# A change to a kernel

A Trainium2 kernel in raw Bass. Each change is traced through the code before it is run; then its result is given, and at the end why.

## The inputs

The reference program's inputs, by name, type and shape:

~~~text
L0_attn_query: float32 [32, 256, 128]
L0_attn_W_qkv: float32 [384, 128]
L0_attn_b_qkv: float32 [384]
L0_attn_W_out: float32 [128, 128]
L0_attn_b_out: float32 [128]
L0_attn_quantum_weights: float32 [4, 8, 8]
L0_attn_photonic_phases: float32 [16, 128]
L0_attn_entanglement_gates: float32 [3, 8, 4]
L0_attn_superposition_logits: float32 [4]
L0_ffn_w_gate: int32 [384, 128]
L0_ffn_w_up: int32 [384, 128]
L0_ffn_w_down: int32 [128, 384]
L1_attn_Wq: float32 [128, 128]
L1_attn_Wk: float32 [128, 128]
L1_attn_Wv: float32 [128, 128]
L1_attn_Wo: float32 [128, 128]
L1_ffn_Wg: float32 [8, 128]
L1_ffn_W1: float32 [8, 128, 512]
L1_ffn_b1: float32 [8, 512]
L1_ffn_W2: float32 [8, 512, 128]
L1_ffn_b2: float32 [8, 128]
~~~

## The kernel

This version passes the check below. Parts that the changes do not touch are left out, as marked.

~~~python
from contextlib import ExitStack
import concourse.bass as bass
from concourse import mybir
F32 = mybir.dt.float32
BF16 = mybir.dt.bfloat16
U32 = mybir.dt.uint32
I32 = mybir.dt.int32
ALU = mybir.AluOpType
ACT = mybir.ActivationFunctionType
AX = mybir.AxisListType.X
P = 128
T = 2
E = 128
NH, HD = 8, 16
NC = 4
# ... lines 16 to 21 left out
NX, CAP, FF = 8, 64, 512
NF = FF // P
GRP = 8
# ... lines 25 to 38 left out
POOL_ORDER = "B1C1A1C1D1B1C1A2C1A4"
ACT_ORDER = "B3D1B1A1C2B1D1B1C1B1A1B2D1B10A1C1B6A1B4A1B1C1B13"
PE_ORDER = "D1B4D2B1A2B1D1B1D1B2C2B1C1B3C1B2C1B5C1B2C1B1C1B4C1B2C1B6"
DVE_ORDER = "C1B1C1B1C1A1B1C1A1C1B1C1D1A1C1D1C1B1A1B2C1B2D1B1D1C1D1C1D1B1C1B1C1B1C1B1C1B1D1C5D2A1C3B1A2B1D1C1B1A1B1A2C1A1C1B1A1D1A1C1A1C1A1D1B1A2C2A2B2A1C1"
def build(nc, A, out):
    x_in = A["L0_attn_query"]
    B = x_in.shape[0]
    ROWS = min(P, B * NX)
    HALVES = B * NX // ROWS
    NG = B // GRP
    assert B % GRP == 0 and ROWS * HALVES == B * NX
    ctx = ExitStack()
    with ctx:
        def sb(name, shape, dt=F32):
            return ctx.enter_context(nc.sbuf_tensor(name, shape, dt))
# ... lines 54 to 56 left out
        def S(name):
            if name not in sems:
                sems[name] = ctx.enter_context(nc.semaphore(name))
            return sems[name]
        arena = sb("arena", [P, ARENA])
        def carver():
            at = [0]
            def carve(name, shape, dt=F32):
                n = 1
                for s in shape[1:]:
                    n *= s
                words = n if dt != BF16 else n // 2
                a = arena[0:shape[0], at[0]:at[0] + words]
                at[0] += words
                assert at[0] <= ARENA, (name, at[0])
                if dt != F32:
                    a = a.bitcast(dt)
                names = "abcde"[:len(shape) - 1]
                return a if len(shape) == 2 else a.rearrange(
                    f"p ({' '.join(names)}) -> p {' '.join(names)}", **dict(zip(names, shape[1:])))
# ... lines 77 to 82 stand in the diff
        w_gate_t = sb("w_gate_t", [P, HID])
        w_up_t = sb("w_up_t", [P, HID])
        w_down_t = sb("w_down_t", [P, NCH, E])
        w_l1 = sb("w_l1", [P, 3 * E])
        w_o = sb("w_o", [P, E])
        w_route_t = sb("w_route_t", [P, NX])
        w1 = sb("w1", [P, NX, FF])
        w2 = sb("w2", [P, NX, NF, E])
        b1 = sb("b1", [P, NX, NF])
        b2_row = sb("b2_row", [1, NX * E])
        row = sb("row", [1, 632])
        rows = sb("rows", [P, 632])
        ones_row = sb("ones_row", [1, P])
        ident = sb("ident", [P, P])
        ident_b = sb("ident_b", [P, P], BF16)
        mask_qk = sb("mask_qk", [P, 2, P], BF16)
        head_rows = sb("head_rows", [P, H1N])
        q_scale = sb("q_scale", [P, 4])
# ... lines 101 to 106 stand in the diff
        sup_w = sb("sup_w", [P, NC])
        ph_v = rows[:, 0:16]
        gates_v = rows[:, 16:112].rearrange("p (l i k) -> p l i k", l=DEPTH, i=NH)
        qw_v = rows[:, 112:116]
        sl_v = rows[:, 116:120]
# ... lines 112 to 119 stand in the diff
        rstd_a = first("rstd_a", [P, T])
        xn_a = first("xn_a", [P, T, E])
        xnt_a = first("xnt_a", [P, T * P])
        qkv = first("qkv", [P, T, 3 * E])
# ... lines 124 to 130 stand in the diff
        gate_sq = first("gate_sq", [P, 2, 4, GW])
        gate_m = first("gate_m", [P, 4, GW])
        gate_p = first("gate_p", [P, 2, 4, GW])
        gate_r = first("gate_r", [P, 2, 4, GW])
        k_both = first("k_both", [P, T, E])
        q_dif = first("q_dif", [P, T, E])
        q_both = first("q_both", [P, T, E])
# ... lines 138 to 143 left out
        probs = first("probs", [P, NC * T * NH, NH])
        z_sum = first("z_sum", [P, NC * T * NH])
        z_inv = first("z_inv", [P, NC * T * NH])
# ... lines 147 to 152 stand in the diff
        rstd_b = first("rstd_b", [P, T])
        xn_b = sb("xn_b", [P, T, E])
        xnt_b = first("xnt_b", [P, T * P])
        x2 = first("x2", [P, T, E])
# ... lines 157 to 160 left out
        xn_d = sb("xn_d", [P, T, E])
        xnt_d = first("xnt_d", [P, T * P])
        x3 = sb("x3", [P, T, E])
# ... lines 164 to 167 left out
        v_one = sb("v_one", [P, T, H1N, 32])
# ... lines 169 to 176 left out
        o_n = first("o_n", [P, T, E])
        o_t = first("o_t", [P, T * P])
        r_max = first("r_max", [P, T])
        r_off = first("r_off", [P, T, NX])
        r_exp = first("r_exp", [P, T, NX])
# ... lines 182 to 203 stand in the diff
        raw_route = start("raw_route", [P, 128])[0:NX, :]
        raw_gate = start("raw_gate", [P, 384])
        raw_up = start("raw_up", [P, 384])
# ... lines 207 to 209 left out
        scaled_down = start("scaled_down", [P, 384])
        ang = start("ang", [P, 836])
        turns = start("turns", [P, 836])
# ... lines 213 to 224 stand in the diff
        pd = psum("pd", [P, 4, 512])
        def chain(sem, steps):
            n = [0]
            def link(eng, b, ins):
                n[0] += 1
                k = n[0]
                ins.then_inc(S(sem), 1)
                yield
                eng.wait_ge(S(sem), b * steps + k)
            return link, n
        def setup_sync(sp):
            def load(dst, src, name="w_in"):
                sp.dma_start(dst, src, allow_slow_non_contiguous=True).then_inc(S(name), 16)
            flat = lambda a, n: A[n].rearrange(a)
            load(row[:, 0:16], flat("a b -> (a b)", "L0_attn_photonic_phases")[0:15 * 129 + 1:129].rearrange("(o n) -> o n", o=1), "row_in")
            load(row[:, 16:112], flat("a b c -> (a b c)", "L0_attn_entanglement_gates").rearrange("(o n) -> o n", o=1), "row_in")
# ... lines 241 to 255 left out
        def setup_scalar_dma(act):
            act.dma_start(w1[:, :, :], A["L1_ffn_W1"].rearrange("e h f -> h e f")).then_inc(S("experts_in"), 16)
            act.dma_start(w2[:, :, :, :], A["L1_ffn_W2"].rearrange("e (c p) h -> p e c h", p=P)).then_inc(S("experts_in"), 16)
            with nc.allow_non_contiguous_dma("4096 single words, once"):
                act.dma_start(b1[:, :, :], A["L1_ffn_b1"].rearrange("e (c p) -> p e c", p=P)).then_inc(S("experts_in"), 16)
            act.dma_start(b2_row[:, :], A["L1_ffn_b2"].rearrange("(o e) h -> o (e h)", o=1)).then_inc(S("experts_in"), 16)
        EXPERTS_IN = 4 * 16
        def setup_gpsimd(g):
            def step(ins):
                ins.then_inc(S("pool_setup"), 1)
            step(g.memset(ident[:, :], 0.0))
            step(g.memset(ident_b[:, :], 0.0))
            step(g.memset(mask_qk[:, :, :], 0.0))
            step(g.memset(neg_half[:, :], -0.5))
            g.wait_ge(S("pool_setup"), 4)
            for m in (ident, ident_b):
                step(g.affine_select(out=m[:, :], in_=m[:, :], compare_op=ALU.not_equal, fill=1.0, base=0,
# ... lines 273 to 280 stand in the diff
                n[0] += 1
                ins.then_inc(S("dve_setup"), 1)
                v.wait_ge(S("dve_setup"), n[0])
            link(v.memset(ones_row[:, :], 1.0))
            v.memset(tiny[:, :], 1e-12).then_inc(S("ones_ready"), 1)
            v.memset(v_one[:, :, :, :], 0.0).then_inc(S("ones_ready"), 1)
            v.memset(state[:, 1, :, :, :], 0.0).then_inc(S("ones_ready"), 1)
# ... lines 288 to 290 left out
            v.wait_ge(S("pool_setup"), POOL_SETUP)
            link(v.tensor_reduce(head_rows[:, :], ident[:, :].rearrange("p (h d) -> p h d", d=DK), AX, ALU.add))
            link(v.tensor_reduce(q_scale[:, :], head_rows[:, :].rearrange("p (g r) -> p r g", r=4), AX, ALU.add))
            link(v.tensor_scalar(q_scale[:, :], q_scale[:, :], -float(DK) ** -0.5, None, ALU.mult))
# ... lines 295 to 340 left out
            v.tensor_scalar(scaled_down, raw_down.bitcast(I32), 0.5 / 127.0, None, ALU.mult).then_inc(S("w_scaled"), 1)
# ... lines 342 to 356 left out
        def setup_tensor(pe):
# ... lines 358 to 360 left out
            pe.matmul(pa[:, 1, 0:128], ones_row[:, :], row[:, 504:632], start=True, stop=True).then_inc(S("rows_ps"), 1)
            pe.wait_ge(S("pool_setup"), POOL_SETUP)
# ... lines 363 to 370 left out
            pe.transpose(pc[:, 0:NX], raw_route, ident[0:NX, 0:NX]).then_inc(S("w_turned"), 1)
            pe.wait_ge(S("setup_done"), 1)
        heads = lambda a, n=NH: a.rearrange("p (i d) -> p i d", d=HD)
        def norm_apply(v, src, mv, rstd, dst, done):
            for t in range(T):
                v.tensor_scalar(dst[:, t, :], src[:, t, :], mv[:, t, 0:1], rstd[:, t:t + 1],
                                ALU.subtract, ALU.mult).then_inc(S(done), 1)
# ... lines 378 to 381 left out
        def vector_a(v, b):
# ... lines 383 to 397 left out
            v.tensor_scalar(var_a[:, :], mv_a[:, :, 1], EPS, None, ALU.add).then_inc(S("a_var"), 1)
# ... lines 399 to 403 left out
            v.tensor_tensor(qkv[:, :, :], pa[:, :, 0:384], bqkv_v.unsqueeze(1).broadcast_to([P, T, 384]),
                            ALU.add).then_inc(S("a_qkvb"), 1)
# ... lines 406 to 416 left out
            v.tensor_tensor(state[:, 0, :, :, :].rearrange("p t k (i d) -> p t (k i) d", d=HD), q4[:, :, 0:16, :],
                            rn[:, :, 0:16].unsqueeze(3).broadcast_to([P, T, 16, HD]), ALU.mult).then_inc(S("a_state"), 1)
# ... lines 419 to 428 left out
            v.tensor_tensor(st[:, 0, :, 0:GW], nxt, gate_p[:, 0, :, :], ALU.add).then_inc(S("a_state"), 1)
# ... lines 430 to 449 left out
            v.tensor_tensor(v_enc[:, :, :].rearrange("p t (i d) -> p t i d", d=HD), q4[:, :, 16:24, :],
                            rn[:, :, 16:24].unsqueeze(3).broadcast_to([P, T, 8, HD]), ALU.mult).then_inc(S("a_venc"), 1)
            assert count_a[0] == DVE_A_STEPS, count_a[0]
            yield
        def vector_c(v, b):
# ... lines 455 to 459 left out
            v.tensor_tensor(q_both[:, :, :], qr, qi, ALU.add).then_inc(S("a_pre"), 1)
# ... lines 461 to 489 left out
            v.tensor_tensor(probs[:, :, :], probs[:, :, :], z_inv[:, :].unsqueeze(2).broadcast_to([P, NC * T * NH, NH]),
                            ALU.mult).then_inc(S("a_probs"), 1)
            yield
            v.wait_ge(S("a_amps"), b + 1)
            for t in range(T):
                for c in range(NC):
# ... lines 496 to 498 left out
                    if k not in ON_POOL:
                        if k >= NWP:
                            v.wait_ge(S("a_wsum"), 8 * b + k - NWP + 1)
# ... lines 502 to 512 left out
            v.tensor_tensor(x1[:, :, :], x0[:, :, :], pa[:, :, 0:128], ALU.add).then_inc(S("x1_ready"), 1)
# ... lines 514 to 528 left out
        def vector_clip(v, b, t):
            v.wait_ge(S("a_mag"), 2 * b + t + 1)
            yield from link_c(v, b, v.tensor_scalar(mag[:, t, :], mag[:, t, :], 1e-6, 1.0, ALU.max, ALU.min))
            v.scalar_tensor_tensor(clipped[:, t, :].bitcast(U32), pa[:, t, :].bitcast(U32), SIGN,
                                   mag[:, t, :].bitcast(U32), ALU.bitwise_and, ALU.bitwise_or).then_inc(S("a_clip"), 1)
        def gpsimd_a(g, b):
# ... lines 535 to 544 left out
            for l in range(1, DEPTH):
                g.wait_ge(S("a_state"), 3 * b + 1 + l)
                for c in range(2):
                    ins = g.tensor_tensor(gate_r[:, c, :, :], st[:, 1 - c, :, HD:E],
# ... lines 549 to 554 left out
        def gpsimd_c(g, b):
# ... lines 556 to 597 left out
        def tensor_a(pe, b):
            pe.wait_ge(S("a_xn"), 2 * b + 2)
            for t in range(T):
                mm = pe.transpose(pa[:, t, 384:512], xn_a[:, t, :], ident[:, :])
# ... lines 602 to 604 left out
            for t in range(T):
                mm = pe.matmul(pa[:, t, 0:384], xnt_a[:, t * P:t * P + P], w_qkv_t[:, :], start=True, stop=True)
            mm.then_inc(S("a_qkv"), 1)
            yield
        def tensor_c(pe, b):
            for t in range(T):
                for c in range(NC):
# ... lines 612 to 620 left out
                    for j in range(NH):
                        mm = pe.matmul(pa[:, t, c * P:c * P + P], wprod[:, k % NWP, j * 128:j * 128 + 128], ident[:, :],
                                       start=(j == 0), stop=(j == NH - 1))
                    mm.then_inc(S("a_wsum"), 1)
            for t in range(T):
# ... lines 626 to 629 left out
                for c in range(NC):
                    mm = pe.matmul(o, clipped[:, t, c * P:c * P + P], w_out_t[:, c, :], start=False, stop=(c == NC - 1))
# ... lines 632 to 651 left out
        def vector_b(v, b):
# ... lines 653 to 657 left out
            for c in range(NCH):
# ... lines 659 to 662 left out
                v.tensor_tensor(hid_t[:, c, :], tanh_g[:, c, :], pd[:, c, 256:512], ALU.mult).then_inc(S("b_hid"), 1)
# ... lines 664 to 670 left out
            for n in range(NPAIR):
# ... lines 672 to 676 left out
                v.tensor_reduce(n_max[:, 1, 2 * n:2 * n + 2], pd[:, s, 128:384], AX, ALU.min).then_inc(S("b_m"), 1)
            assert count_b[0] == DVE_B_STEPS, count_b[0]
            yield
        def vector_d(v, b):
# ... lines 681 to 686 left out
            v.tensor_tensor(o_n[:, :, :].rearrange("p t (a c d) -> p c (t a) d", c=2, d=DK), o9[:, :, :, 0:DK],
                            inv.unsqueeze(3).broadcast_to([P, 2, H1N, DK]), ALU.mult).then_inc(S("b_on"), 1)
            yield
            v.wait_ge(S("b_attn"), b + 1)
            v.wait_ge(S("x3_gone"), 16 * b + 1)
            v.tensor_tensor(x3[:, :, :], x2[:, :, :], pd[:, 3, 256:512].rearrange("p (t n) -> p t n", t=T),
                            ALU.add).then_inc(S("x3_ready"), 1)
# ... lines 694 to 707 left out
            v.tensor_scalar(var_d[:, :], mv_d[:, :, 1], EPS, None, ALU.add).then_inc(S("d_var"), 1)
            yield
            v.wait_ge(S("d_rstd"), b + 1)
            v.wait_ge(S("xn4_gone"), 16 * b + 1)
# ... lines 712 to 722 left out
            v.tensor_tensor(gate_p_all[:, :, bass.ds(b * NX, NX)], r_exp[:, :, :],
                            r_inv[:, :].unsqueeze(2).broadcast_to([P, T, NX]), ALU.mult).then_inc(S("b_gate"), 1)
            assert count_d[0] == DVE_D_STEPS, count_d[0]
            yield
        def gpsimd_b(g, b):
# ... lines 728 to 731 left out
        def gpsimd_d(g, b):
# ... lines 733 to 735 left out
        def scalar_xnt(act, b, n):
            act.wait_ge(S("b_xnt"), 2 * b + n + 1)
            act.activation(xnt_b[:, :], pc[:, 0:256], ACT.Copy).then_inc(S("b_xnts"), 1)
        def scalar_b(act, b):
            scalar_xnt(act, b, 0)
            for c in range(NCH):
                yield
                act.wait_ge(S("b_gu"), 3 * b + c + 1)
                act.activation(tanh_g[:, c, :], pd[:, c, 0:256], ACT.Tanh, scale=0.5).then_inc(S("b_tanh"), 1)
# ... lines 745 to 749 left out
            for r in SEQ[0::4]:
                act.activation(q_m[:, r, :], pb[:, 0:256], ACT.Identity, scale=q_scale[:, r:r + 1]).then_inc(S("b_qk"), 1)
# ... lines 752 to 756 left out
            def exponents(s):
                n = s // 2
                bank = pd[:, 2 * (n % 2) + s % 2, :]
# ... lines 760 to 767 left out
            def turned(s):
# ... lines 769 to 771 left out
                act.activation(p_t[:, s % 8, :], pb[:, 0:384], ACT.Copy).then_inc(S("b_pt"), 1)
# ... lines 773 to 784 left out
            act.activation(o_raw[:, :], pc[:, :], ACT.Copy).then_inc(S("b_oraw"), 1)
            yield
        def scalar_d(act, b):
            act.wait_ge(S("b_ot"), b + 1)
            act.activation(o_t[:, :], pd[:, 3, 0:256], ACT.Copy).then_inc(S("b_ots"), 1)
            yield
            act.wait_ge(S("d_xnt"), b + 1)
            act.activation(xnt_d[:, :], pd[:, 3, 0:256], ACT.Copy).then_inc(S("d_xnts"), 1)
# ... lines 793 to 796 left out
        def tensor_xnt(pe, b, n):
# ... lines 798 to 801 left out
            pe.transpose(pc[:, 128:256], xn_b[:, 1, :], ident[:, :]).then_inc(S("b_xnt"), 1)
            yield
            pe.wait_ge(S("b_xnts"), 2 * b + n + 1)
        def tensor_b(pe, b):
# ... lines 806 to 814 left out
            for t in range(T):
                for c in range(NCH):
                    mm = pe.matmul(pc[:, 256 + t * P:384 + t * P], hid_t[:, c, t * P:t * P + P], w_down_t[:, c, :],
                                   start=(c == 0), stop=(c == NCH - 1))
            mm.then_inc(S("b_ffn"), 1)
# ... lines 820 to 823 left out
            for t in range(T):
                mm = pe.matmul(pc[:, 256 + t * P:384 + t * P], xnt_b[:, t * P:t * P + P], w_l1[:, 256:384], start=True, stop=True)
            mm.then_inc(S("b_qkv"), 1)
            def on_diagonal(o):
                return o.rearrange("p (a n) -> p a n", n=P)[:, 0:3:2, :]
            def scores(n):
# ... lines 830 to 841 left out
                for (g, r), o in heads_of:
                    rows_of = slice(32 * g, 32 * g + 32)
                    mm = pe.matmul(o[:, 128:384], q_m[rows_of, r, P:2 * P], k_t[rows_of, :], start=False, stop=True,
                                   skip_group_check=True)
                mm.then_inc(S("b_s"), 1)
            def turn(s):
# ... lines 848 to 850 left out
                for j in range(3):
                    mm = pe.transpose(pb[:, j * P:j * P + P], p_raw[:, s % 3, j * P:j * P + P], ident[:, :])
                mm.then_inc(S("b_p_read"), 1)
            def values(q):
                if q == 0:
                    pe.wait_ge(S("b_v"), b + 1)
                pe.wait_ge(S("b_pt"), H1N * b + 4 * q + 4)
                strips = [(SEQ[4 * q + j], p_t[:, (4 * q + j) % 8, :], pc[32 * j:32 * j + 32, q // 2 * 256:q // 2 * 256 + 256])
                          for j in range(4)]
                for h, p, o in strips:
                    pe.matmul(o, v_one[:, 0, h, :], p[:, 0:256], start=(q % 2 == 0), stop=False, skip_group_check=True)
                for h, p, o in strips:
                    mm = pe.matmul(o[:, 128:256], v_one[:, 1, h, :], p[:, 256:384], start=False, stop=(q % 2 == 1),
                                   skip_group_check=True)
                mm.then_inc(S("b_pv"), 1)
# ... lines 866 to 881 left out
        def tensor_d(pe, b):
            pe.wait_ge(S("b_oraw"), b + 1)
            for k in range(2 * T):
                mm = pe.transpose(pd[:, 3, k * P:k * P + P], o_raw[:, k * P:k * P + P], ident[:, :])
            mm.then_inc(S("b_o9"), 1)
# ... lines 887 to 889 left out
            pe.transpose(pd[:, 3, 128:256], o_n[:, 1, :], ident[:, :]).then_inc(S("b_ot"), 1)
            yield
            pe.wait_ge(S("b_ots"), b + 1)
            for t in range(T):
                mm = pe.matmul(pd[:, 3, 256 + t * P:384 + t * P], o_t[:, t * P:t * P + P], w_o[:, :], start=True, stop=True)
            mm.then_inc(S("b_attn"), 1)
            yield
            pe.wait_ge(S("d_xn"), 2 * b + 2)
            for t in range(T):
                mm = pe.transpose(pd[:, 3, t * P:t * P + P], xn_d[:, t, :], ident[:, :])
            mm.then_inc(S("d_xnt"), 1)
            yield
            pe.wait_ge(S("d_xnts"), b + 1)
            for t in range(T):
                mm = pe.matmul(pd[:, 3, 256 + t * NX:256 + t * NX + NX], xnt_d[:, t * P:t * P + P], w_route_t[:, :],
                               start=True, stop=True)
            mm.then_inc(S("b_logits"), 1)
            yield
        tiles = lambda a: a.rearrange("(t p) e -> p t e", p=P)
        def load_x(sp, b):
            if not (isinstance(b, int) and b == 0):
                sp.wait_ge(S("a_xn"), 2 * b)
            sp.dma_start(x_land[:, :, :], tiles(x_in[b])).then_inc(S("x_in"), 16)
        def load_x0(sp, b):
            if not (isinstance(b, int) and b == 0):
                sp.wait_ge(S("x1_ready"), b)
            sp.dma_start(x0[:, :, :], tiles(x_in[b])).then_inc(S("x0_in"), 16)
        def sync_d(sp, b):
            sp.wait_ge(S("x3_ready"), b + 1)
# ... lines 919 to 986 stand in the diff
        def store_out(sp, g, m):
# ... lines 988 to 1030 stand in the diff
                v.wait_ge(S(f"out_gone_{m % 2}"), 16 * (NM // 2 * g + m // 2) + 1)
                for b, bank in enumerate(banks(m)):
# ... lines 1033 to 1048 stand in the diff
                    if f == 0 and e >= 2:
# ... lines 1050 to 1066 stand in the diff
                        pe.wait_ge(S("c_gelu"), NX * NF * g + NF * (e - 1) + f + 1)
                    pe.matmul(pd[:, f, :], w1[:, e, f * P:f * P + P], x_sel[:, e, :, :].rearrange("p b s -> p (b s)"),
                              start=True, stop=True).then_inc(S("c_h"), 1)
            def down(e):
# ... lines 1071 to 1076 stand in the diff
                        mm = pe.matmul(o, h_act[:, e % 2, f, m * P:m * P + P], w2[:, e, f, :], start=(f == 0), stop=(f == NF - 1))
                mm.then_inc(S("c_y"), 1)
            for e in range(NX + 1):
                if e < NX:
# ... lines 1081 to 1097 stand in the diff
        def together(eng, stages, at, order):
            run = {s: stages[s](eng, at[s]) for s in at}
            for s in pieces_of(order):
# ... lines 1101 to 1106 stand in the diff
            together(eng, stages, {"A": 2, "C": 1, "B": 0}, order)
# ... lines 1108 to 1115 stand in the diff
            setup_sync(sp)
            load_x(sp, 0)
            load_x(sp, 1)
            load_x0(sp, 0)
# ... lines 1120 to 1122 left out
            load_x0(sp, 2)
            with sp.Fori(3, B - 1) as b:
                load_x(sp, b + 1)
                sync_d(sp, b - 3)
# ... lines 1127 to 1166 stand in the diff
            setup_vector(v)
            for name in ("x3_gone", "xn4_gone"):
                v.sem_inc(S(name), 1)
# ... lines 1170 to 1178 stand in the diff
        "L0_attn_superposition_logits", "L0_ffn_w_gate", "L0_ffn_w_up", "L0_ffn_w_down",
        "L1_attn_Wq", "L1_attn_Wk", "L1_attn_Wv", "L1_attn_Wo",
        "L1_ffn_Wg", "L1_ffn_W1", "L1_ffn_b1", "L1_ffn_W2", "L1_ffn_b2"]
def kernel(**inputs):
# ... lines 1183 to 1188 left out
    for name in _INS:
        a = _np.ascontiguousarray(inputs[name])
        arrays[f"in_{name}"] = a
        args[name] = nc.dram_tensor(f"in_{name}", a.shape, _mybir.dt.from_np(a.dtype), kind="ExternalInput").ap()
# ... lines 1193 to 1197 left out
~~~

## The check

Each version is built for the chip and then run in the instruction-level simulator with its race detector on. The run must end, and the outputs must be finite and agree with the reference within bounds. A version can fail by a data race, a semaphore race, a deadlock, NaN or inf, wrong values, a read of memory that it has not written, or a refusal by the build. The simulator fills memory that was never written with NaN and refuses most reads of bytes that still belong to an earlier tile.

## Change 1, to the kernel above

~~~diff
--- before.py
+++ after.py
@@ -77,6 +77,7 @@
             return carve
         first, third = carver(), carver()
         x3_d = nc.dram_tensor("x3_scratch", (B, T * P, E), F32, kind="Internal").ap()
+        chosen_d = nc.dram_tensor("chosen_scratch", (B, NX * CAP), F32, kind="Internal").ap()
         xn4_d = nc.dram_tensor("xn4_scratch", (B, T * P, E), F32, kind="Internal").ap()
         w_qkv_t = sb("w_qkv_t", [P, 3 * E])
         w_out_t = sb("w_out_t", [P, NC, E])
@@ -101,6 +102,7 @@
         neg_half = sb("neg_half", [P, 48])
         spare = sb("spare", [P, 4])
         tiny = sb("tiny", [P, 1])
+        token_of = sb("token_of", [P, T])
         c_diag = sb("c_diag", [P, DEPTH, 2, NH * HD])
         c_cross = sb("c_cross", [P, DEPTH, NH * HD])
         g_circuit = sb("g_circuit", [P, NC])
@@ -112,8 +114,8 @@
         bqkv_v = rows[:, 120:504]
         bout_row = row[:, 504:632]
         x_land = sb("x_land", [P, T, E])
+        NWP = 3
         x0 = first("x0", [P, T, E])
-        x1 = first("x1", [P, T, E])
         stats_a = first("stats_a", [P, T, 6])
         mv_a = first("mv_a", [P, T, 2])
         var_a = first("var_a", [P, T])
@@ -124,7 +126,6 @@
         qkv_sq = first("qkv_sq", [P, T * 3 * E])
         ssq = first("ssq", [P, 48])
         rnorm = first("rnorm", [P, 48])
-        state = sb("state", [P, 2, T, 2, E])
         v_enc = first("v_enc", [P, T, E])
         v_sum = first("v_sum", [P, T, HD])
         v_sign = first("v_sign", [P, T, HD], U32)
@@ -147,6 +148,10 @@
         amps = first("amps", [P, NC, T, NH, NH])
         mag = first("mag", [P, T, NC * P])
         clipped = first("clipped", [P, T, NC * P])
+        prod = first("prod", [P, T, 3, 1024])
+        wprod = first("wprod", [P, NWP, 1024])
+        x1 = first("x1", [P, T, E])
+        state = sb("state", [P, 2, T, 2, E])
         stats_b = first("stats_b", [P, T, 6])
         mv_b = first("mv_b", [P, T, 2])
         var_b = first("var_b", [P, T])
@@ -182,22 +187,26 @@
         r_sum = first("r_sum", [P, T])
         r_inv = first("r_inv", [P, T])
         gate_p_all = sb("gate_p_all", [P, T, B * NX])
-        prod = first("prod", [P, T, 3, 1024])
-        NWP = 3
-        wprod = first("wprod", [P, NWP, 1024])
-        x_rows = [third(f"x_rows_{i}", [P, NX, E]) for i in range(4)]
+        RING = 3
+        SPREADS = 3
+        index_of = [third(f"index_of_{i}", [P, NX * CAP]) for i in range(RING)]
+        xn4_rows = [third(f"xn4_rows_{i}", [P, T, E]) for i in range(RING)]
+        picks = [third(f"picks_{i}", [P, T, NX * CAP]) for i in range(RING)]
+        x_sel = third("x_sel", [P, NX, GRP, CAP])
+        g_rows = third("g_rows", [P, HALVES, 256])
+        g_left = third("g_left", [P, HALVES, 256])
+        g_val = third("g_val", [P, HALVES, CAP])
+        g_at = third("g_at", [P, HALVES, CAP], U32)
+        g_twice = third("g_twice", [P, HALVES, 2, 2 * CAP])
+        b2_all = third("b2_all", [P, NX, E])
+        token_ids = third("token_ids", [P, T * P])
+        chosen_at = third("chosen_at", [P, B // 2 * NX])
+        chosen_gate = third("chosen_gate", [P, B // 2 * NX])
+        h_act = third("h_act", [P, 2, NF, GRP * CAP])
+        y_exp = third("y_exp", [P, NX, GRP // 2, E])
         x3_pair = [third(f"x3_pair_{i}", [P, 2, T, E]) for i in range(2)]
         y_out = [third(f"y_out_{i}", [P, 2, T, E]) for i in range(2)]
-        x_sel = third("x_sel", [P, NX, GRP, CAP])
-        h_act = third("h_act", [P, 2, NF, GRP * CAP])
-        y_exp = third("y_exp", [P, NX, GRP // 2, E])
-        spread = third("spread", [P, GRP // 2, NX, T * P])
-        b2_all = third("b2_all", [P, NX, E])
-        token_ids = third("token_ids", [P, T * P])
-        row_of_batch = third("row_of_batch", [P, B // 2, NX])
-        chosen_at = third("chosen_at", [P, B // 2 * NX])
-        chosen_row = third("chosen_row", [P, B // 2 * NX], U32)
-        chosen_gate = third("chosen_gate", [P, B // 2 * NX])
+        spread = third("spread", [P, SPREADS, NX, T * P])
         start = carver()
         raw = start("raw", [P, 384])
         raw_out = start("raw_out", [P, 128])
@@ -213,12 +222,6 @@
         sines = start("sines", [P, 836])
         tmp = start("tmp", [P, 384])
         wout_s = start("wout_s", [P, 128])
-        choice = carver()
-        g_rows = choice("g_rows", [P, HALVES, 256])
-        g_left = choice("g_left", [P, HALVES, 256])
-        g_val = choice("g_val", [P, HALVES, CAP])
-        g_at = choice("g_at", [P, HALVES, CAP], U32)
-        g_twice = choice("g_twice", [P, HALVES, 2, 2 * CAP])
         pa = psum("pa", [P, T, 512])
         pb = psum("pb", [P, 512])
         pc = psum("pc", [P, 512])
@@ -273,8 +276,9 @@
                                      pattern=[[-1, P]], channel_multiplier=1))
             step(g.affine_select(out=mask_qk[:, :, :], in_=mask_qk[:, :, :], compare_op=ALU.is_ge, fill=MASKED, base=0,
                                  pattern=[[0, 2], [-1, P]], channel_multiplier=1))
-            g.wait_ge(S("pool_setup"), 7)
-        POOL_SETUP = 7
+            step(g.iota(token_of[:, :], [[P, T]], base=0, channel_multiplier=1, allow_small_or_imprecise_dtypes=True))
+            g.wait_ge(S("pool_setup"), 8)
+        POOL_SETUP = 8
         def setup_vector(v):
             n = [0]
             def link(ins):
@@ -919,68 +923,106 @@
             sp.dma_start(tiles(x3_d[b]), x3[:, :, :]).then_inc(S("x3_gone"), 16)
             sp.wait_ge(S("d_xn"), 2 * b + 2)
             sp.dma_start(tiles(xn4_d[b]), xn_d[:, :, :]).then_inc(S("xn4_gone"), 16)
-        def vector_choose(v):
-            n = [0]
+        R = ROWS
+        NM = GRP // 2
+        PAIRS_FREE = {"c_added": 2, "out_gone_0": 1, "out_gone_1": 1}
+        def half_rows(h):
+            return pa[0:R, 0, 0:256] if h == 0 else pb[0:R, 0:256]
+        def half_lists(h, kind):
+            return pa[:, kind, 0:R] if h == 0 else pd[:, kind, 0:R]
+        def tensor_rows(pe, h):
+            pe.wait_ge(S("b_gate"), B // HALVES * (h + 1))
+            for t in range(T):
+                mm = pe.transpose(half_rows(h)[:, t * P:t * P + P], gate_p_all[:, t, h * R:h * R + R], ident[:, :])
+            mm.then_inc(S("rows_turned"), 1)
+        def tensor_lists(pe, h):
+            pe.wait_ge(S("listed"), 2 * h + 2)
+            for kind in range(2):
+                mm = pe.transpose(half_lists(h, kind), g_twice[0:R, h, kind, :], ident[0:R, 0:R])
+            mm.then_inc(S("lists_turned"), 1)
+        def tensor_b2(pe, i, bank):
+            mm = pe.matmul(bank, ones_row[:, :], b2_row[:, i * 512:i * 512 + 512], start=True, stop=True)
+            mm.then_inc(S("b2_turned"), 1)
+        def vector_b2(v, i, bank):
+            v.wait_ge(S("b2_turned"), i + 1)
+            v.tensor_copy(b2_all[:, i * 4:i * 4 + 4, :].rearrange("p e h -> p (e h)"), bank).then_inc(S("b2_spread"), 1)
+        CHOOSE_STEPS = 1 + 3 * (CAP // 8)
+        def vector_half(v, h):
+            n = [h * CHOOSE_STEPS]
             def link(ins):
                 n[0] += 1
                 ins.then_inc(S("dve_choose"), 1)
                 v.wait_ge(S("dve_choose"), n[0])
-            v.wait_ge(S("rows_turned"), 1)
-            R = ROWS
-            for h in range(HALVES):
-                link(v.tensor_copy(g_rows[0:R, h, :], pd[0:R, h, 0:256]))
-            src = g_rows
+            v.wait_ge(S("rows_turned"), h + 1)
+            link(v.tensor_copy(g_rows[0:R, h, :], half_rows(h)))
+            left = g_rows
             for k in range(CAP // 8):
+                yield
                 top = slice(8 * k, 8 * k + 8)
-                for h in range(HALVES):
-                    v.max(g_val[0:R, h, top], src[0:R, h, :]).then_inc(S("dve_choose"), 1)
-                    n[0] += 1
-                v.wait_ge(S("dve_choose"), n[0])
-                for h in range(HALVES):
-                    v.max_index(g_at[0:R, h, top], g_val[0:R, h, top], src[0:R, h, :]).then_inc(S("dve_choose"), 1)
-                    n[0] += 1
-                v.wait_ge(S("dve_choose"), n[0])
-                for h in range(HALVES):
-                    v.match_replace(g_left[0:R, h, :], g_val[0:R, h, top], src[0:R, h, :], -1.0).then_inc(S("dve_choose"), 1)
-                    n[0] += 1
-                v.wait_ge(S("dve_choose"), n[0])
-                src = g_left
-            for h in range(HALVES):
-                for kind, got in enumerate((g_at, g_val)):
-                    v.tensor_copy(g_twice[0:R, h, kind, :].rearrange("p (b s) -> p b s", b=2),
-                                  got[0:R, h, :].unsqueeze(1).broadcast_to([R, 2, CAP])).then_inc(S("listed"), 1)
-            v.wait_ge(S("lists_turned"), 1)
+                link(v.max(g_val[0:R, h, top], left[0:R, h, :]))
+                link(v.max_index(g_at[0:R, h, top], g_val[0:R, h, top], left[0:R, h, :]))
+                link(v.match_replace(g_left[0:R, h, :], g_val[0:R, h, top], left[0:R, h, :], -1.0))
+                left = g_left
+            yield
+            for kind, got in enumerate((g_at, g_val)):
+                v.tensor_copy(g_twice[0:R, h, kind, :].rearrange("p (b s) -> p b s", b=2),
+                              got[0:R, h, :].unsqueeze(1).broadcast_to([R, 2, CAP])).then_inc(S("listed"), 1)
+            yield
+        def vector_lists(v, h):
+            v.wait_ge(S("lists_turned"), h + 1)
+            cols = slice(h * R // 2, h * R // 2 + R // 2)
             for kind, dst in enumerate((chosen_at, chosen_gate)):
                 for odd in range(2):
                     half = slice(odd * CAP, odd * CAP + CAP)
-                    link(v.tensor_copy(dst[half, :].rearrange("p (m e) -> p m e", e=NX),
-                                       pd[half, 2 + kind, 0:B * NX].rearrange("p (m b e) -> p m b e", b=2, e=NX)[:, :, odd, :]))
-            v.wait_ge(S("numbers"), 3)
-            v.tensor_tensor(chosen_row[:, :], chosen_at[:, :], row_of_batch[:, :, :].rearrange("p m e -> p (m e)"),
-                            ALU.add).then_inc(S("chosen"), 1)
-            v.wait_ge(S("b2_turned"), 1)
-            for i in range(2):
-                v.tensor_copy(b2_all[:, i * 4:i * 4 + 4, :].rearrange("p e h -> p (e h)"), pa[:, i, :]).then_inc(S("b2_spread"), 1)
-            v.wait_ge(S("b2_spread"), 2)
-        def tensor_choose(pe):
-            pe.wait_ge(S("b_gate"), B)
-            R = ROWS
-            for h in range(HALVES):
-                for t in range(T):
-                    mm = pe.transpose(pd[0:R, h, t * P:t * P + P], gate_p_all[:, t, h * R:h * R + R], ident[:, :])
-            mm.then_inc(S("rows_turned"), 1)
-            pe.wait_ge(S("x1_ready"), B)
-            pe.wait_ge(S("experts_in"), EXPERTS_IN)
-            for i in range(2):
-                mm = pe.matmul(pa[:, i, :], ones_row[:, :], b2_row[:, i * 512:i * 512 + 512], start=True, stop=True)
-            mm.then_inc(S("b2_turned"), 1)
-            pe.wait_ge(S("listed"), 2 * HALVES)
-            for kind in range(2):
-                for h in range(HALVES):
-                    mm = pe.transpose(pd[:, 2 + kind, h * 128:h * 128 + R], g_twice[0:R, h, kind, :], ident[0:R, 0:R])
-            mm.then_inc(S("lists_turned"), 1)
-        NM = GRP // 2
-        PAIRS_FREE = {"c_added": 2, "out_gone_0": 1, "out_gone_1": 1}
+                    v.tensor_copy(dst[half, cols].rearrange("p (m e) -> p m e", e=NX),
+                                  half_lists(h, kind)[half, :].rearrange("p (m b e) -> p m b e", b=2, e=NX)[:, :, odd, :])\
+                        .then_inc(S("chosen"), 1)
+        def gpsimd_numbers(gp):
+            gp.wait_ge(S("x1_ready"), B)
+            gp.iota(token_ids[:, :], [[1, T * P]], base=0, channel_multiplier=0, allow_small_or_imprecise_dtypes=True)\
+                .then_inc(S("numbers"), 1)
+        def store_lists(sp, h):
+            sp.wait_ge(S("listed"), 2 * h + 2)
+            half = slice(h * B // 2, h * B // 2 + B // 2)
+            sp.dma_start(chosen_d[half, :].rearrange("b (e s) -> (b e) s", e=NX), g_twice[0:R, h, 0, 0:CAP])\
+                .then_inc(S("lists_out"), 16)
+        def load_choice(sp, u):
+            i = u % RING
+            sp.wait_ge(S("lists_out"), 16 * (u // (B // 2)) + 16)
+            if u >= RING:
+                sp.wait_ge(S("c_turned"), u - RING + 1)
+            sp.dma_start(index_of[i], chosen_d[u:u + 1, :].broadcast_to([P, NX * CAP])).then_inc(S(f"c_in_{i}"), 16)
+            sp.dma_start(xn4_rows[i], tiles(xn4_d[u])).then_inc(S(f"c_in_{i}"), 16)
+        def vector_picks(v, u):
+            i = u % RING
+            v.wait_ge(S(f"c_in_{i}"), 32 * (u // RING) + 32)
+            if u >= RING:
+                v.wait_ge(S("c_turned"), u - RING + 1)
+            for t in range(T):
+                v.tensor_scalar(picks[i][:, t, :], index_of[i], token_of[:, t:t + 1], None, ALU.is_equal)\
+                    .then_inc(S("c_picks"), 1)
+        def pick_bank(u):
+            g, j = divmod(u, GRP)
+            if j // 2 % 2 == 0:
+                return pa[:, j % 2, :]
+            return (pb, pc)[j % 2][:, :] if g == 0 else pd[:, 2 + j % 2, :]
+        def tensor_pick(pe, u):
+            g, j = divmod(u, GRP)
+            i = u % RING
+            pe.wait_ge(S("c_picks"), T * u + T)
+            pe.wait_ge(S(f"c_in_{i}"), 32 * (u // RING) + 32)
+            if j >= 4:
+                pe.wait_ge(S("c_xsel"), u - 3)
+            for t in range(T):
+                mm = pe.matmul(pick_bank(u), xn4_rows[i][:, t, :], picks[i][:, t, :], start=(t == 0), stop=(t == T - 1))
+            mm.then_inc(S("c_turned"), 1)
+        def scalar_pick(act, u):
+            act.wait_ge(S("c_turned"), u + 1)
+            act.activation(x_sel[:, :, u % GRP, :], pick_bank(u).rearrange("p (e s) -> p e s", e=NX), ACT.Copy)\
+                .then_inc(S("c_xsel"), 1)
+        def pairs(d, g, m):
+            flat = d.rearrange("b (t p) e -> p (b t) e", p=P)
+            return flat[:, g * (GRP * T) + m * 2 * T:g * (GRP * T) + m * 2 * T + 2 * T, :]
         def load_x3(sp, g, m):
             sp.wait_ge(S("c_added"), g * NM + m + 1)
             sp.dma_start(x3_pair[m % 2].rearrange("p b t e -> p (b t) e"), pairs(x3_d, g, m)).then_inc(S(f"c_x3_in_{m % 2}"), 16)
@@ -988,43 +1030,46 @@
             sp.wait_ge(S("c_added"), g * NM + m + 3)
             sp.dma_start(pairs(out, g, m), y_out[m % 2].rearrange("p b t e -> p (b t) e")).then_inc(S(f"out_gone_{m % 2}"), 16)
         def sync_experts(sp, g):
+            if g == 0:
+                sp.wait_ge(S("b_gate"), B)
+                sp.wait_ge(S("x3_gone"), 16 * B + 1)
             load_x3(sp, g, 0)
             load_x3(sp, g, 1)
+            if g == 0:
+                store_lists(sp, 1)
+            if g < NG - 1:
+                for j in range(GRP):
+                    load_choice(sp, (g + 1) * GRP + j)
             for m in range(NM):
                 store_out(sp, g, m)
                 if m + 2 < NM:
                     load_x3(sp, g, m + 2)
-        def pairs(d, g, m):
-            flat = d.rearrange("b (t p) e -> p (b t) e", p=P)
-            return flat[:, bass.ds(g * (GRP * T) + m * 2 * T, 2 * T), :]
-        def gpsimd_numbers(gp):
-            gp.wait_ge(S("b_gate"), B)
-            gp.iota(token_ids[:, :], [[1, T * P]], base=0, channel_multiplier=0, allow_small_or_imprecise_dtypes=True)\
-                .then_inc(S("numbers"), 1)
-            for odd in range(2):
-                half = slice(odd * CAP, odd * CAP + CAP)
-                gp.wait_ge(S("numbers"), odd + 1)
-                gp.iota(row_of_batch[half, :, :], [[2 * T * P, B // 2], [0, NX]], base=odd * T * P, channel_multiplier=0,
-                        allow_small_or_imprecise_dtypes=True).then_inc(S("numbers"), 1)
-        def gpsimd_gather(gp, k):
-            m = k % NM
-            if k >= NM:
-                gp.wait_ge(S("c_turned"), 2 * (k - NM) + 2)
+        def vector_spread(v, g, m):
+            k = g * NM + m
+            if k >= SPREADS:
+                v.wait_ge(S("c_scattered"), k - SPREADS + 1)
             for e in range(NX):
                 c = k * NX + e
-                gp.indirect_dma_start(x_rows[m][:, e, :], None, xn4_d.rearrange("b n e -> (b n) e"),
-                                      bass.IndirectOffsetOnAxis(ap=chosen_row[:, c:c + 1], axis=0)).then_inc(S(f"c_rows_in_{m}"), 16)
+                ins = v.tensor_scalar(spread[:, k % SPREADS, e, :], token_ids[:, :], chosen_at[:, c:c + 1], chosen_gate[:, c:c + 1],
+                                      ALU.is_equal, ALU.mult)
+            ins.then_inc(S("c_spread"), 1)
         def vector_experts(v, g):
-            for m in range(NM):
-                for e in range(NX):
-                    c = bass.ds(g * (NM * NX) + m * NX + e, 1)
-                    ins = v.tensor_scalar(spread[:, m, e, :], token_ids[:, :], chosen_at[:, c], chosen_gate[:, c],
-                                          ALU.is_equal, ALU.mult)
-                ins.then_inc(S("c_spread"), 1)
+            half = vector_half(v, 1) if g == 0 else iter(())
             for e in range(NX):
+                if e in (0, 1, 3):
+                    vector_spread(v, g, (0, 1, None, 2)[e])
+                elif e < 7:
+                    for _ in range(3):
+                        next(half, None)
                 v.wait_ge(S("c_y"), NX * g + e + 1)
                 v.tensor_tensor(y_exp[:, e, :, :], pa[:, e % 2, :].rearrange("p (m n) -> p m n", m=NM),
                                 b2_all[:, e, :].unsqueeze(1).broadcast_to([P, NM, E]), ALU.add).then_inc(S("c_yexp"), 1)
+            assert next(half, None) is None
+            if g == 0:
+                vector_lists(v, 1)
+            if g < NG - 1:
+                for j in range(GRP):
+                    vector_picks(v, (g + 1) * GRP + j)
             for m in range(NM):
                 v.wait_ge(S(f"c_x3_in_{m % 2}"), 16 * (NM // 2 * g + m // 2) + 16)
                 v.wait_ge(S("c_scattered"), NM * g + m + 1)
@@ -1033,16 +1078,11 @@
                     y = v.tensor_tensor(y_out[m % 2][:, b, :, :].rearrange("p t e -> p (t e)"),
                                         x3_pair[m % 2][:, b, :, :].rearrange("p t e -> p (t e)"), bank[:, 0:256], ALU.add)
                 y.then_inc(S("c_added"), 1)
+                if m == 0:
+                    vector_spread(v, g, 3)
         def banks(m):
-            return (pc, pb) if m % 2 == 0 else (pd[:, 0, :], pd[:, 1, :])
-        def row_bank(m, i):
-            return pa[:, i, :] if m % 2 == 0 else pd[:, 2 + i, :]
+            return (pc, pb) if m % 2 == 0 else (pa[:, 0, :], pa[:, 1, :])
         def scalar_experts(act, g):
-            for m in range(NM):
-                for i in range(2):
-                    act.wait_ge(S("c_turned"), GRP * g + 2 * m + i + 1)
-                    act.activation(x_sel[:, 4 * i:4 * i + 4, 2 * m:2 * m + 2, :].rearrange("p e b s -> p e (b s)"),
-                                   row_bank(m, i).rearrange("p (e n) -> p e n", e=4), ACT.Copy).then_inc(S("c_xsel"), 1)
             for e in range(NX):
                 for f in range(NF):
                     act.wait_ge(S("c_h"), NX * NF * g + NF * e + f + 1)
@@ -1050,17 +1090,15 @@
                         act.wait_ge(S("c_y"), NX * g + e - 1)
                     act.activation(h_act[:, e % 2, f, :], pd[:, f, :], ACT.Gelu_apprx_tanh, bias=b1[:, e, f:f + 1])\
                         .then_inc(S("c_gelu"), 1)
+            if g < NG - 1:
+                for j in range(GRP):
+                    scalar_pick(act, (g + 1) * GRP + j)
         def tensor_experts(pe, g):
-            for m in range(NM):
-                pe.wait_ge(S(f"c_rows_in_{m}"), 16 * NX * g + 16 * NX)
-                for i in range(2):
-                    if m >= 2:
-                        pe.wait_ge(S("c_xsel"), GRP * g + 2 * (m - 2) + i + 1)
-                    for e in range(4):
-                        mm = pe.transpose(row_bank(m, i)[:, e * P:e * P + P], x_rows[m][:, 4 * i + e, :], ident[:, :])
-                    mm.then_inc(S("c_turned"), 1)
             pe.wait_ge(S("c_xsel"), GRP * g + GRP)
-            pe.wait_ge(S("c_added"), NM * g + 2)
+            if g == 0:
+                tensor_rows(pe, 1)
+            if g == 1:
+                pe.wait_ge(S("chosen"), 8)
             def up(e):
                 for f in range(NF):
                     if e:
@@ -1071,6 +1109,8 @@
                 pe.wait_ge(S("c_gelu"), NX * NF * g + NF * e + NF)
                 if e >= 2:
                     pe.wait_ge(S("c_yexp"), NX * g + e - 1)
+                else:
+                    pe.wait_ge(S("c_added"), NM * g + 2)
                 for m in range(NM):
                     o = pa[:, e % 2, m * E:m * E + E]
                     for f in range(NF):
@@ -1081,17 +1121,62 @@
                     up(e)
                 if e:
                     down(e - 1)
+            if g == 0:
+                tensor_lists(pe, 1)
             pe.wait_ge(S("c_yexp"), NX * g + NX)
-            pe.wait_ge(S("c_spread"), NM * g + NM)
+            if g < NG - 1:
+                for j in range(GRP):
+                    tensor_pick(pe, (g + 1) * GRP + j)
+                pe.wait_ge(S("c_xsel"), GRP * (g + 1) + GRP)
             for m in range(NM):
+                pe.wait_ge(S("c_spread"), NM * g + m + 1)
                 pe.wait_ge(S("c_added"), NM * g + m + 1)
                 for t in range(T):
                     for e in range(NX):
                         for b, bank in enumerate(banks(m)):
                             lo = b * CAP
-                            mm = pe.matmul(bank[:, t * E:t * E + E], spread[lo:lo + CAP, m, e, t * P:t * P + P],
+                            mm = pe.matmul(bank[:, t * E:t * E + E], spread[lo:lo + CAP, (g * NM + m) % SPREADS, e, t * P:t * P + P],
                                            y_exp[lo:lo + CAP, e, m, :], start=(e == 0), stop=(e == NX - 1))
                 mm.then_inc(S("c_scattered"), 1)
+        def tensor_first_half(pe):
+            pe.wait_ge(S("x1_ready"), B)
+            pe.wait_ge(S("experts_in"), EXPERTS_IN)
+            tensor_rows(pe, 0)
+            tensor_b2(pe, 0, pa[:, 1, :])
+        def tensor_second_b2(pe):
+            pe.wait_ge(S("dve_choose"), 1)
+            tensor_b2(pe, 1, pa[:, 0, :])
+        def tensor_first_lists(pe):
+            pe.wait_ge(S("b2_spread"), 2)
+            tensor_lists(pe, 0)
+        def tensor_first_picks(pe):
+            yield
+            yield
+            pe.wait_ge(S("chosen"), 4)
+            for u in range(RING):
+                tensor_pick(pe, u)
+            yield
+            yield
+            for u in range(RING, GRP):
+                tensor_pick(pe, u)
+            yield
+        def vector_first_half(v):
+            choosing = vector_half(v, 0)
+            next(choosing)
+            yield
+            vector_b2(v, 0, pa[:, 1, :])
+            for _ in choosing:
+                yield
+        def vector_first_picks(v):
+            v.wait_ge(S("numbers"), 1)
+            vector_lists(v, 0)
+            for u in range(GRP):
+                yield
+                vector_picks(v, u)
+        def scalar_first_picks(act):
+            for u in range(GRP):
+                scalar_pick(act, u)
+                yield
         def pieces_of(order):
             runs = order.replace("A", " A").replace("B", " B").replace("C", " C").replace("D", " D").split()
             return "".join(r[0] * int(r[1:]) for r in runs)
@@ -1101,6 +1186,15 @@
                 if s in run:
                     next(run[s])
             assert all(next(r, "end") == "end" for r in run.values())
+        def beside(eng, stages, at, order, extra):
+            run = {s: stages[s](eng, at[s]) for s in at}
+            for s in pieces_of(order):
+                if s in run:
+                    next(run[s])
+                    next(extra, None)
+            assert all(next(r, "end") == "end" for r in run.values())
+            for _ in extra:
+                pass
         def sequences(eng, order, **stages):
             together(eng, stages, {"A": 0}, order)
             together(eng, stages, {"A": 1, "C": 0}, order)
@@ -1108,8 +1202,6 @@
             with eng.Fori(3, B) as b:
                 together(eng, stages, {"A": b, "C": b - 1, "B": b - 2, "D": b - 3}, order)
             together(eng, stages, {"C": B - 1, "B": B - 2, "D": B - 3}, order)
-            together(eng, stages, {"B": B - 1, "D": B - 2}, order)
-            together(eng, stages, {"D": B - 1}, order)
         block = ctx.enter_context(nc.Block())
         @block.sync
         def _(sp):
@@ -1127,40 +1219,48 @@
                 load_x0(sp, b)
             sync_d(sp, B - 4)
             load_x0(sp, B - 1)
-            for k in range(3):
-                sync_d(sp, B - 3 + k)
-            sp.wait_ge(S("x3_gone"), 16 * B + 1)
+            sync_d(sp, B - 3)
+            sync_d(sp, B - 2)
+            sp.wait_ge(S("x1_ready"), B)
+            store_lists(sp, 0)
+            for u in range(GRP):
+                load_choice(sp, u)
+            sync_d(sp, B - 1)
             sp.wait_ge(S("xn4_gone"), 16 * B + 1)
-            sp.wait_ge(S("chosen"), 1)
-            with sp.Fori(0, NG) as g:
+            for g in range(NG):
                 sync_experts(sp, g)
             for i in range(2):
                 sp.wait_ge(S(f"out_gone_{i}"), 16 * (NM // 2) * NG + 1)
         @block.gpsimd
         def _(g):
             setup_gpsimd(g)
-            sequences(g, POOL_ORDER, A=gpsimd_a, C=gpsimd_c, B=gpsimd_b, D=gpsimd_d)
+            at_end = dict(C=gpsimd_c, B=gpsimd_b, D=gpsimd_d)
+            sequences(g, POOL_ORDER, A=gpsimd_a, **at_end)
+            together(g, at_end, {"B": B - 1, "D": B - 2}, POOL_ORDER)
             gpsimd_numbers(g)
-            g.wait_ge(S("chosen"), 1)
-            g.wait_ge(S("xn4_gone"), 16 * B + 1)
-            for k in range(NG * NM):
-                gpsimd_gather(g, k)
+            together(g, at_end, {"D": B - 1}, POOL_ORDER)
         @block.scalar
         def _(act):
             setup_scalar_dma(act)
             setup_scalar(act)
             act.wait_ge(S("pool_setup"), POOL_SETUP)
-            sequences(act, ACT_ORDER, A=scalar_a, C=scalar_c, B=scalar_b, D=scalar_d)
-            act.wait_ge(S("experts_in"), EXPERTS_IN)
-            with act.Fori(0, NG) as g:
+            at_end = dict(C=scalar_c, B=scalar_b, D=scalar_d)
+            sequences(act, ACT_ORDER, A=scalar_a, **at_end)
+            together(act, at_end, {"B": B - 1, "D": B - 2}, ACT_ORDER)
+            beside(act, at_end, {"D": B - 1}, ACT_ORDER, scalar_first_picks(act))
+            for g in range(NG):
                 scalar_experts(act, g)
         @block.tensor
         def _(pe):
             setup_tensor(pe)
-            sequences(pe, PE_ORDER, A=tensor_a, C=tensor_c, B=tensor_b, D=tensor_d)
-            tensor_choose(pe)
-            pe.wait_ge(S("b2_spread"), 2)
-            with pe.Fori(0, NG) as g:
+            at_end = dict(C=tensor_c, B=tensor_b, D=tensor_d)
+            sequences(pe, PE_ORDER, A=tensor_a, **at_end)
+            tensor_first_half(pe)
+            together(pe, at_end, {"B": B - 1, "D": B - 2}, PE_ORDER)
+            tensor_second_b2(pe)
+            tensor_first_lists(pe)
+            beside(pe, at_end, {"D": B - 1}, PE_ORDER, tensor_first_picks(pe))
+            for g in range(NG):
                 tensor_experts(pe, g)
         @block.vector
         def _(v):
@@ -1170,9 +1270,12 @@
             for name, count in PAIRS_FREE.items():
                 v.sem_inc(S(name), count)
             v.wait_ge(S("pool_setup"), POOL_SETUP)
-            sequences(v, DVE_ORDER, A=vector_a, C=vector_c, B=vector_b, D=vector_d)
-            vector_choose(v)
-            with v.Fori(0, NG) as g:
+            at_end = dict(C=vector_c, B=vector_b, D=vector_d)
+            sequences(v, DVE_ORDER, A=vector_a, **at_end)
+            beside(v, at_end, {"B": B - 1, "D": B - 2}, DVE_ORDER, vector_first_half(v))
+            vector_b2(v, 1, pa[:, 0, :])
+            beside(v, at_end, {"D": B - 1}, DVE_ORDER, vector_first_picks(v))
+            for g in range(NG):
                 vector_experts(v, g)
 _INS = ["L0_attn_query", "L0_attn_W_qkv", "L0_attn_b_qkv", "L0_attn_W_out", "L0_attn_b_out",
         "L0_attn_quantum_weights", "L0_attn_photonic_phases", "L0_attn_entanglement_gates",
~~~

### Trace

1. Hunks in order.
   - New DRAM `chosen_d` and SBUF `token_of`.
   - `x1`, `prod`, `wprod` move inside `first`; `state` stays a separate tensor.
   - `third` is laid out anew: rings of three `index_of`, `xn4_rows`, `picks`; the choice buffers now sit inside it; `spread` shrinks to 3 slots.
   - Pool setup gains an iota (7 to 8).
   - The choice is split into halves (`rows_turned`, `listed`, `lists_turned`, `chosen`, `dve_choose`, `b2_turned`, `b2_spread`).
   - Indirect gathers become one-hot matmuls (`c_in_i`, `c_picks`, `c_turned`, `c_xsel`).
   - Scatter banks become pc/pb and pa0/pa1.
   - The tail stages B(B-1), D(B-2), D(B-1) are interleaved with this work; the group loop is unrolled.

2. Sizes. `chosen_at` with B=32 gives HALVES=2, R=128, NG=4. `third` in words: index_of 0-1536, xn4_rows -2304, picks -5376, x_sel -9472, g_* -11264, b2_all -12288, token_ids -12544, chosen_* -12800, h_act -16896, y_exp -20992, x3_pair -22016, y_out -23040, spread -29184. The old total was 28416. The ARENA value is left out; the printed `first` buffers alone pass 19000 before stage B's several thousand words. No overflow can be shown.

3. Do early `third` buffers hit live stage B/D data? The printed `first` entries through `clipped` sum to at least 9844 words; prod (6144) and wprod (3072) follow, so `x1` starts at 19060 or later and stage B buffers after it. Everything written before D(B-1) ends lies below 12800, over A/C buffers only. PE waits `x1_ready` B before `rows_turned`, Pool waits it before token_ids, SP before the first list store and load. Those accesses are ordered behind C(B-1). x3_pair sits higher, and SP waits `b_gate` B first. Closed.

4. First half. `tensor_rows(0)` waits `b_gate` 16, covering columns 0:128. It fills pa0; b2 part 0 fills pa1. Vector copies pa0 and raises `dve_choose` to 1; only then does PE write b2 part 1 into pa0. `tensor_first_lists` waits `b2_spread` 2 and `listed` 2 before overwriting both banks. No bank meets two engines.

5. The old `v.wait_ge(S("b2_spread"), 2)` is gone. Does Vector read its own b2_all unfenced? PE waits `b2_spread` 2 before `lists_turned`, and Vector waits `lists_turned` in `vector_lists(0)`. For `chosen_at`, PE waits `chosen` 4 before pick 0, and Vector's picks 3 wait `c_turned` 1. Both reads are fenced through PE. `numbers` 1 covers token_ids.

6. Choice counts: 1+3*8=25 steps, and half 1 starts at n=25. The generator needs 11 calls to finish; e=2,4,5,6 give 12, so `next(half, None) is None` holds and `listed` reaches 4 before e=7.

7. Data of the picks: the iota gives t*128+p, matching `tiles`. The matmul of xn4_rows[token,E] with picks[token,512] yields [E,(e s)], one full bank, copied to x_sel[:, :, u%8, :]. The list store maps row (b e), 64 slots, to chosen_d[b, e*64+s]. Column slices for half h are 64h to 64h+63, with m=8, b=2, e=8. The indices agree.

8. Are xn4_d rows 0-7 in DRAM when SP loads them? SP passed sync_d(B-2), waiting `d_xn` 2(B-2)+2; Vector had waited `xn4_gone` 16(B-2)+1, so batches through B-3 had landed. Later groups load after `xn4_gone` 16B+1. Ordered.

9. Deadlock around D(B-1). SP issues sync_d(B-1) only after load_choice(7), which waits `c_turned` 5. PE has five D pieces: picks 0-2 come after piece 3 (attn), picks 3-7 after piece 5 (logits).
   - Vector makes lists after its piece 1 and picks 0,1,2 after pieces 2,3,4; of PE's signals piece 3 needs only `b_attn`, already issued by PE.
   - Scalar has three D pieces. Pick 0 after o_t needs `c_turned` 1, which follows attn, which follows `b_ots`. Pick 1 after xnt needs 2.
   - Vector's picks 6, after piece 8 of 12, wait `c_turned` 4, behind PE's logits and so behind `d_xn`. The softmax operations remaining after xn (max, offset, sum, inverse, gate) place xn no later than piece 7.
   - PE pick 4 needs `c_xsel` 1; pick 6 needs 3, given after Scalar's exponent piece, which Vector can feed because picks 6, the last ahead of its offset, need `c_turned` only up to 4.
   Vector D(B-1) waits x3_gone and xn4_gone for B-1 batches, met by sync_d(B-2). No cycle appears, though some vector_d lines are left out.

10. Ring reuse: u=3 reloads slot 0 after `c_turned` 1, and that pick waited `c_picks` 2, so index_of, xn4_rows and picks are all free. `c_in_0` must reach 64, the sum of both pairs. Two DMAs share the semaphore, but only full totals are waited on, as the Trainium skill on DMA completion counts requires.

11. Banks of the picks. Group 0 uses pa0, pa1, pb, pc twice. pc was released by `b_oraw` B, pb by the earlier `b_pt` waits, pa by `chosen` 4. u=4..7 wait `c_xsel` u-3. Later groups use pa and pd2/pd3, after `c_yexp` and after every gelu that down(7) waited for.

12. Half 1: rows go to pb after `c_xsel` 8; lists go to pd0/pd1 after down(7), all gelu reads finished. Vector reads pd0/pd1 while PE picks use pa, pd2, pd3. PE at g=1 waits `chosen` 8 before up reuses pd0. Scatter into pb follows `listed` 4, hence after the g_rows copy.

13. Scatter: `c_added` starts at 2. At g=1, m=0 waits 5, which m=2 of g=0 gives; m=1 waits 6, given by m=3. down(0) and down(1) wait 4g+2, freeing pa0/pa1. Spread k=3 waits `c_scattered` 1 and is made after the m=0 add, while PE's m=3 waits for it. k=4 waits 2, and k=8 reads half-1 columns behind `chosen` 8. This runs through g=3, where no picks follow.

14. Removed scalar `experts_in` wait: b1 is read after `c_h`, and PE waited EXPERTS_IN before its first b2 matmul. The order is inherited. Choices for u=16 wait `lists_out` 32, and store_lists(1) is issued at g=0.

15. No fault was found. The riskiest new access is the tail interleave with SP's loads ahead of sync_d(B-1), closed by PE's picks 0-4 needing nothing from that store. Residual doubt lies in the unseen ARENA and D lines. The forecast is a pass.

Verdict before the run: it passes the check (chance of passing: 80 in 100).

### Result

The version passed the check. It also gave the right result on a Trainium2 chip.

## Why change 1 passed

A near version deadlocked:

~~~text
DeadlockException: Deadlock detected!
simulate(): machine quiescent with 17 timeline(s) still parked — deadlock:
  core 0 I-1284: parked on SemWait { wait: SyncWait { sync_type: semaphore, id: 115, ant_name: Some("c_turned"), wait_mode: sem_ge_imm, wait_value: Some(12), wait_reg: None }, receive_overhead_ns: 8 }
  core 0 I-191: parked on SemWait { wait: SyncWait { sync_type: semaphore, id: 117, ant_name: Some("c_added"), wait_mode: sem_ge_imm, wait_value: Some(3), wait_reg: None }, receive_overhead_ns: 0 }
[cut]
~~~

From that version to this one:

~~~diff
--- before.py
+++ after.py
@@ -1031,6 +1031,4 @@
             sp.dma_start(pairs(out, g, m), y_out[m % 2].rearrange("p b t e -> p (b t) e")).then_inc(S(f"out_gone_{m % 2}"), 16)
         def sync_experts(sp, g):
-            for j in range(RING if g else GRP, GRP):
-                load_choice(sp, g * GRP + j)
             if g == 0:
                 sp.wait_ge(S("b_gate"), B)
@@ -1041,5 +1039,5 @@
                 store_lists(sp, 1)
             if g < NG - 1:
-                for j in range(RING):
+                for j in range(GRP):
                     load_choice(sp, (g + 1) * GRP + j)
             for m in range(NM):
~~~

The easiest place to break is SP's program order in `sync_experts`. In group g, `tensor_experts` runs `tensor_pick` for all eight batches of group g+1 before its scatters, and Vector likewise runs all eight `vector_picks` before its adds. So all eight choice loads must be issued before SP waits for an add of group g. `for j in range(GRP):` around `load_choice(sp, (g + 1) * GRP + j)` stands above `store_out`, and does this.

The ring does not block it. Load 11 waits `c_turned` 9 and load 15 waits 13, which picks 8 and 12 give. The two x3 loads that stand ahead of the choice loads in group 0 need only `c_added` 1 and 2, preset to 2.

The near version loaded only 8, 9 and 10 there and left 11 to 15 to the start of `sync_experts(1)`, behind `store_out(0, 0)`. That store waits `c_added` 0+0+3 = 3, the value I-191 is parked on. The first add needs `c_scattered` 1, which PE gives only after pick 15, and pick 11 had no data. `c_turned` therefore stops at 11. I-1284, waiting for 12, is likely `scalar_pick` of batch 11. The rule comes from the code and the message: each engine runs its own stream in order, so a load placed behind a wait on its own consumer never issues.

The trace in hindsight. The forecast was right, but the trace never closed the near fault's place. Step 13 follows `c_added` for scatters and down, step 10 takes only u=3, and step 8 says only that later groups load after `xn4_gone`; SP's loads 8 to 15 against the `store_out` wait for 3 are not traced. Step 9 did the matching work for the tail. Step 9 rested partly on left-out vector_d lines, step 11 on left-out `b_pt` waits, and step 2 left ARENA open. The pass settles that the arena holds the new layout and that the tail does not deadlock in the run shape.

To carry over. When work for the next group is pulled ahead of this group's last phase, check that the loading engine issues every load that work needs before its first wait on that last phase, with ring reuse counted for the last load too.
